# A change to a kernel

A Trainium2 kernel in raw Bass. Each change is traced through the code before it is run; then its result is given, and at the end why.

## The inputs

The reference program's inputs, by name, type and shape:

~~~text
x: float32 [4, 256, 256]
ctx_512: float32 [4, 256, 64]
L0_xattn_W0: float32 [8, 64, 32]
L0_xattn_a_self0: float32 [8, 32]
L0_xattn_a_neigh0: float32 [8, 32]
L0_xattn_b0: float32 [8, 32]
L0_xattn_W1: float32 [8, 256, 32]
L0_xattn_a_self1: float32 [8, 32]
L0_xattn_a_neigh1: float32 [8, 32]
L0_xattn_b1: float32 [8, 32]
L0_ffn_w_router: float32 [256, 8]
L0_ffn_w_gate: float32 [8, 256, 512]
L0_ffn_w_up: float32 [8, 256, 512]
L0_ffn_w_down: float32 [8, 512, 256]
L1_xattn_Wq: float32 [64, 64]
L1_xattn_Wk: float32 [64, 64]
L1_xattn_gamma_raw: float32 []
L1_ffn_ln1_w: float32 [256]
L1_ffn_ln2_w: float32 [256]
L1_ffn_Wq: float32 [256, 4096]
L1_ffn_Wk: float32 [256, 512]
L1_ffn_Wv: float32 [256, 512]
L1_ffn_Wo: float32 [4096, 256]
L1_ffn_Wr: float32 [256, 32]
L1_ffn_expert_bias: float32 [32]
L1_ffn_Wg: float32 [32, 256, 128]
L1_ffn_Wu: float32 [32, 256, 128]
L1_ffn_Wd: float32 [32, 128, 256]
L1_ffn_Wsg: float32 [256, 128]
L1_ffn_Wsu: float32 [256, 128]
L1_ffn_Wsd: float32 [128, 256]
~~~

## The kernel

This version passes the check below. Parts that the changes do not touch are left out, as marked.

~~~python
from contextlib import ExitStack
import numpy as np
import concourse.bass as bass
from concourse import mybir
P = 128
B, N, D = 4, 256, 256
T = B * N // P
NT = N // P
HC = D // P
FC = 64
GH, GO = 8, 32
E0, I0, K0 = 8, 512, 2
E1, I1, K1 = 32, 128, 8
TOPK = int(N * 0.3)
NH, KV, HD = 32, 4, 128
REP = NH // KV
EPS = 1e-5
MASK = 1e10
NEG = 0.2
ROW = 32
TR = ROW + 2 * GH
QUAD = 4
PAD = 16
RING = 6
O_RING = 6
SLOTS = B * N * K0
TILES = (SLOTS + E0 * (P - 1)) // P
GU = HC * I0
WROW = 3 * GU
ROUND = float(2 ** 23)
F32 = mybir.dt.float32
F32R = mybir.dt.float32r
BF16 = mybir.dt.bfloat16
I32 = mybir.dt.int32
ALU = mybir.AluOpType
ACT = mybir.ActivationFunctionType
X = mybir.AxisListType.X
def split_product(pe, out, lhs, rhs, first, last):
    pe.matmul(out, lhs[0], rhs[0], start=first, stop=False)
    pe.matmul(out, lhs[0], rhs[1], start=False, stop=False)
    return pe.matmul(out, lhs[1], rhs[0], start=False, stop=last)
def bcast(ap, where, count):
    return ap.unsqueeze(where).to_broadcast(
        list(ap.shape[:where]) + [count] + list(ap.shape[where:]))
class Chain:
    def __init__(self, eng, sem):
        self.eng, self.sem, self.n = eng, sem, 0
    def link(self, ins):
        self.n += 1
        ins.then_inc(self.sem, 1)
        self.eng.wait_ge(self.sem, self.n)
    def restart(self):
        self.eng.sem_clear(self.sem)
        self.n = 0
EARLY = ((0, 0), (1, 0), (2, 0), (0, 1), (1, 1), (2, 1), (3, 0), (3, 1))
AHEAD = 3
def expert_steps(eng, steps, body):
    for s in range(AHEAD, len(EARLY)):
        body(s, s % 4)
    turns = (steps - len(EARLY) - 1) // 4
    with eng.Fori(0, turns) as i:
        for m in range(4):
            body(i * 4 + (len(EARLY) + m), m)
    for s in range(len(EARLY) + 4 * turns, steps):
        body(s, s % 4)
def build(nc, x, ctxT, W0, W1, a_self0, a_neigh0, a_self1, a_neigh1, b01,
          w_router, w_gate, w_up, w_down, WqT, WkT, gamma, ln1, ln2, Wq, Wk, Wv, Wo, Wr, ebias,
          Wg, Wu, Wd, ident_in, ind_in, rope_q, rope_k, causal_in, before_in, out):
    with ExitStack() as ctx:
        def sb(name, shape, dt=F32):
            return ctx.enter_context(nc.sbuf_tensor(name, shape, dt))
        def sem(name):
            return ctx.enter_context(nc.semaphore(name))
        bank = [ctx.enter_context(nc.psum_tensor(f"bank{i}", [P, 512], F32)) for i in range(8)]
        xs = sb("xs", [P, T, D])
        actT = sb("actT", [P, HC, B * N])
        norm = sb("norm", [P, T, D])
# ... lines 78 to 102 left out
        padded = sb("padded", [P, T, 16])
        kept = sb("kept", [P, T, 16])
        rtop = sb("rtop", [P, T, 8])
        wt1 = sb("wt1", [P, E1 + 1, T])
        wr0 = sb("wr0", [P, HC, E0])
# ... lines 108 to 110 left out
        slot = sb("slot", [P, K0, T], I32)
        w_tok = sb("w_tok", [P, K0, T])
# ... lines 113 to 116 left out
        adj = flat(norm).rearrange("p (a u n) -> p a u n", a=B, u=NT)
# ... lines 118 to 121 left out
        hgT = flat(norm)[:, 0:2 * I0].rearrange("p (a c n) -> p a c n", a=2, c=I0 // P)
        x1T = route[:].rearrange("p a t e -> p (a t e)")[:, 0:2 * HC * N].rearrange("p (a c n) -> p a c n", a=2, c=HC)
        early = ctx.enter_context(ExitStack())
        def sb_early(name, shape, dt=F32):
            return early.enter_context(nc.sbuf_tensor(name, shape, dt))
# ... lines 127 to 133 left out
        first_use = early.enter_context(ExitStack())
        qkT = first_use.enter_context(nc.sbuf_tensor("qkT", [FC, 2, B * N], F32))
        ind_f = first_use.enter_context(nc.sbuf_tensor("ind_f", [TR, GH, P + PAD], F32))
        first_use.close()
        alphaT = sb_early("alphaT", [P, 2, QUAD, NT, N])
        w0 = sb_early("w0", [FC, D])
        w1 = sb_early("w1", [P, HC, D])
        bT = sb_early("bT", [P, 2, HC])
        bT1 = sb_early("bT1", [P, 2, HC])
        wst0 = sb_early("wst0", [FC, TR])
        wst1 = sb_early("wst1", [P, HC, TR])
        ind = sb_early("ind", [TR, GH, P + PAD], F32R)
        st_parts = sb_early("st_parts", [TR, 2, N], F32R)
        edge_min = sb_early("edge_min", [P, RING, 2])
        neg_rstd = sb_early("neg_rstd", [P, T])
        one_w = sb_early("one_w", [P, GO])
        g_scale = sb_early("g_scale", [P, N])
        g_out = sb_early("g_out", [P, 2, N])
        g_exp = sb_early("g_exp", [P, N])
        g_pos = sb_early("g_pos", [P, 2, N])
        w_all = sb_early("w_all", [P, E0, 3, GU])
        early.close()
        wq_g = sb("wq_g", [P, HC, REP * HD])
        wk_g = sb("wk_g", [P, HC, HD])
        nought = sb("nought", [P, 2 * D], BF16)
        sparse = ctx.enter_context(ExitStack())
        def sb_sparse(name, shape, dt=F32):
            return sparse.enter_context(nc.sbuf_tensor(name, shape, dt))
        xg = sb_sparse("xg", [P, 3, D])
        xgT = sb_sparse("xgT", [P, 2, HC, P])
        gact = sb_sparse("gact", [P, 2, I0])
        hid = sb_sparse("hid", [P, 2, I0])
        yg = sb_sparse("yg", [P, 3, D])
# ... lines 167 to 173 stand in the diff
        ends = sb_sparse("ends", [P, TILES, E0])
        owner = sb_sparse("owner", [P, TILES])
        w_at = sb_sparse("w_at", [P, TILES], I32)
        last = sb_sparse("last", [P, 2, T])
        sparse.close()
        actT_r = sb("actT_r", [P, 2, HC, B * N], F32R)
        parts = ctx.enter_context(ExitStack())
        def sb_parts(name, shape, dt=F32R):
            return parts.enter_context(nc.sbuf_tensor(name, shape, dt))
        gate_r = sb_parts("gate_r", [P, 2, 2, HC, I1])
        up_r = sb_parts("up_r", [P, 2, 2, HC, I1])
        down_r = sb_parts("down_r", [P, 2, 2, I1 // P, D])
        hidT = sb_parts("hidT", [P, 2, 2, I1 // P, 512])
        gate_0 = sb_parts("gate_0", [P, 2, HC, I1])
        up_0 = sb_parts("up_0", [P, 2, HC, I1])
        down_0 = sb_parts("down_0", [P, 2, I1 // P, D])
        silu = sb_parts("silu", [P, 2, 512], F32)
        hidf = sb_parts("hidf", [P, 2, 512], F32)
        parts.close()
        wqk_r = sb("wqk_r", [P, 2, 2, HC, (REP + 1) * HD], F32R)
        swap = sb("swap", [P, 2, 512])
        o_ring = sb("o_ring", [P, O_RING, 2, N], F32R)
        gathered = ctx.enter_context(ExitStack())
        gathered.enter_context(nc.sbuf_tensor("first_wo", [P, 2, REP, D], F32))
        ytok = gathered.enter_context(nc.sbuf_tensor("ytok", [P, K0, T, D], F32))
        gathered.close()
        wo_r = sb("wo_r", [P, 2, 2, REP, D], F32R)
        rot_c = sb("rot_c", [P, 2, 512])
        rot_s = sb("rot_s", [P, 2, 512])
        qT = flat(norm).rearrange("p (a n) -> p a n", a=4)
        prob = sb("prob", [P, 4, 3 * P])
        pmin = sb("pmin", [P, 4, 2])
        psum_ = sb("psum_", [P, 4, 2])
        pinv = sb("pinv", [P, 4, 2])
        probT = sb("probT", [P, 2, 3 * P])
        norm2 = sb("norm2", [P, T // 2, D])
        ms = sb("ms", [P, T])
        rms = sb("rms", [P, T])
        wo_g = sb("wo_g", [P, REP, D])
        gate_w = sb("gate_w", [P, 2, HC, I1])
        up_w = sb("up_w", [P, 2, HC, I1])
        down_w = sb("down_w", [P, 2, I1 // P, D])
        x_rows = nc.dram_tensor("x_rows", (TILES * P, D), F32, kind="Internal").ap()
        y_rows = nc.dram_tensor("y_rows", (TILES * P, D), F32, kind="Internal").ap()
        S = {n: sem(n) for n in (
            "x_in", "ident_in", "const_in", "gat_in", "gat1_in", "sim_in", "w_all_in", "before_in",
            "zero_out", "xg_in0", "xg_in1", "xg_in2", "y_out0", "y_out1", "y_out2",
            *(f"tok_in{t}" for t in range(T)),
            "att_in", "wqk_in", "wv_in", "wo_in", "moe_in0", "moe_in1",
# ... lines 223 to 229 stand in the diff
            "st_ready", "feat_ready", "feat_copied", "st_copied", "adj_ready",
            "adj_bias", "z_ready", "z_copied", "z_rest", "z_pool", "z_dve", "edge_done", "alpha_done", "alphaT_ready",
            "alphaT_act", "alphaT_dve", "av_done", "g_norm", "g_max", "g_exps", "g_elu",
            "x1_ready", "x1_added",
            "rstd_done", "norm_done", "normT_ready", "normT_copied",
            "aT_ready", "aT_used", "tok_var", "tok_sd", "x3_var", "x3_sd",
            "logit_ready", "rexp_done", "rmax_done", "sq_done", "ms_done", "rms_done", "norm2_done", "norm2T_ready", "x3_added",
            "gu1", "silu1", "hid1", "down1", "acc1", "whi1", "wlo1", "hidf1", "hidh1", "actT_hi", "actT_lo",
            "wqk_hi", "wqk_lo", "wo_hi", "wo_lo",
            "q_ready", "q_swapped", "q_taken", "q_sin", "q_rot",
            "s_ready", "s_shift", "p_exp", "p_inv", "p_norm", "pT_ready", "pT_copied",
            "o_ready", "o_high", "o_copied", "o_used", "wo_added", "nought_set",
            "out_done")}
        expert_in = {1: (S["moe_in0"], S["moe_in1"])}
        mix = {
            1: dict(E=E1 + 1, IC=I1 // P, scale=1.0, wt=wt1, gu=S["gu1"], silu=S["silu1"],
                    hid=S["hid1"], down=S["down1"], acc=S["acc1"], whi=S["whi1"], wlo=S["wlo1"],
                    hidf=S["hidf1"], hidh=S["hidh1"], src=(Wg, Wu, Wd)),
        }
        ROUNDS = 2 * B
        UNITS = GH
        QUADS = GH // QUAD
        ALL = ROUNDS * UNITS
        ALLQ = ROUNDS * QUADS
        LAST = ALL + 11
        def starts_in(k, lead):
            r, off = divmod(k + lead, UNITS)
            return r if off == 0 and 1 <= r < ROUNDS else None
        def quad_at(k, lag):
            j, off = divmod(k - lag - 9, QUAD)
            return j if off == 0 and 0 <= j < ALLQ else None
        def round_at(k, lag):
            r, off = divmod(k - lag, UNITS)
# ... lines 263 to 268 left out
        Q_BANK, S_BANK, PT_BANK, O_BANK, W_BANK = bank[0:2], bank[2:4], bank[4], bank[5], bank[6:8]
# ... lines 270 to 283 left out
        def turn2_bank(t):
            return (Q_BANK[0], Q_BANK[1], bank[1], bank[3])[t // 2][:, t % 2 * D:t % 2 * D + D]
        def logit_bank(half):
            return (Q_BANK[0] if half == 0 else bank[6])[:, 0:T // 2 * E1].rearrange("p (t e) -> p t e", t=T // 2)
# ... lines 288 to 297 left out
        def turn_bank(t):
            return (W_BANK[t] if t < 2 else bank[2 + t]) if t < 4 else Q_BANK[jobs_ahead(list(ROWS_AT)[t // 2 - 2]) % 2][:, t % 2 * D:t % 2 * D + D]
        def norm_rows(t):
            return norm[:, t, :] if t < 4 else norm2[:, t - 4, :]
# ... lines 302 to 312 left out
        def _(sp):
# ... lines 314 to 334 left out
            for e in range(E0):
# ... lines 336 to 350 left out
            def load_experts(which):
                m = mix[which]
                for e in range(2):
                    load_expert(which, e, e)
                pairs = (m["E"] - 2) // 2
                with sp.Fori(0, pairs) as i:
                    for par in range(2):
                        e = i * 2 + (2 + par)
                        sp.wait_ge(m["wlo"], e * 3 - 3)
                        sp.sem_inc(S["sp_held"])
                        load_expert(which, e, par)
                for e in range(2 + 2 * pairs, m["E"]):
                    sp.wait_ge(m["wlo"], 3 * e - 3)
                    load_expert(which, e, e % 2)
            def load_queries(g):
                sp.dma_start(wq_g[:], Wq.rearrange("(c p) n -> p c n", p=P)[
                    :, :, g * REP * HD:(g + 1) * REP * HD]).then_inc(S["wqk_in"], 16)
                sp.dma_start(wk_g[:], Wk.rearrange("(c p) n -> p c n", p=P)[
                    :, :, g * HD:(g + 1) * HD]).then_inc(S["wqk_in"], 16)
            def load_values(g):
                sp.dma_start(wv_g[:, g % 2], Wv.rearrange("(c p) n -> p c n", p=P)[
                    :, :, g * HD:(g + 1) * HD]).then_inc(S["wv_in"], 16)
            sp.wait_ge(S["x1_added"], B)
            sp.dma_start(rq[:], rope_q).then_inc(S["att_in"], 16)
            sp.dma_start(rk[:], rope_k).then_inc(S["att_in"], 16)
            sp.dma_start(before[:], before_in).then_inc(S["before_in"], 16)
            load_queries(0)
            for g in range(2):
                load_values(g)
            def load_rows(j):
                if j >= 3:
                    sp.wait_ge(S["xg_turned"], j - 2)
                sp.dma_start(xg[:, j % 3, :], x_rows[j * P:j * P + P, :]).then_inc(S[f"xg_in{j % 3}"], 16)
            def store_rows(j):
                sp.wait_ge(S["y_copied"], j + 1)
                sp.dma_start(y_rows[j * P:j * P + P, :], yg[:, j % 3, :]).then_inc(S[f"y_out{j % 3}"], 16)
            sp.wait_ge(S["rows_out"], 16 * K0 * T)
            for j in range(3):
                load_rows(j)
            for j in range(TILES):
                store_rows(j)
                if j + 3 < TILES:
                    load_rows(j + 3)
                if j == 11:
                    sp.wait_ge(S["wqk_lo"], len(WQK_PARTS))
                    load_queries(1)
            def load_output(g):
                sp.dma_start(wo_g[:], Wo.rearrange("(g r p) n -> g p r n", g=KV, p=P)[g]).then_inc(S["wo_in"], 16)
            sp.wait_ge(S["tok_in3"], 16 * K0)
            load_output(0)
            for g in range(1, KV):
                if g >= 2:
                    sp.wait_ge(S["wqk_lo"], len(WQK_PARTS) * g)
                    load_queries(g)
                    sp.wait_ge(S["q_ready"], g * JOBS + 1)
                    load_values(g)
                sp.wait_ge(S["wo_lo"], REP // 2 * g)
                load_output(g)
            load_experts(1)
            for half in range(2):
                sp.wait_ge(mix[1]["acc"], 4 * E1 + 2 * half + 2)
                sp.dma_start(out.rearrange("b (u p) c -> p (b u) c", p=P)[:, 4 * half:4 * half + 4],
                             xs[:, 4 * half:4 * half + 4, :]).then_inc(S["out_done"], 16)
            sp.wait_ge(S["out_done"], 32)
        @block.tensor
# ... lines 416 to 421 stand in the diff
                                  start=True, stop=True).then_inc(S["qk_ready"], 1)
                pe.wait_ge(S["qk_copied"], 4)
                for t in range(T):
                    if t >= 4:
                        pe.wait_ge(S["sim_copied"], t - 3)
                    pe.matmul(bank[4 + t % 4][:, 0:N], qkT[:, 0, t * P:t * P + P],
                              qkT[:, 1, t // NT * N:t // NT * N + N], start=True, stop=True
                              ).then_inc(S["sim_ready"], 1)
            def graph_attention():
                FEAT, MISC, ZB, PTB, OB = bank[0], bank[1], bank[2:4], bank[4:6], bank[6:8]
                pe.wait_ge(S["wa_done"], 1)
                def sources(r):
                    layer, b = divmod(r, B)
                    if layer == 0:
                        return 1, lambda c: ctx_all[:, b * N:b * N + N]
                    return HC, lambda c: h1T[:, b, c, :]
                def prep(r):
                    if r >= B:
                        pe.wait_ge(S["g_elu"], QUADS * (r - B + 1))
                    if r >= 1:
                        pe.wait_ge(S["st_copied"], 2 * r)
                    ks, src = sources(r)
                    for c in range(ks):
                        mm = pe.matmul(MISC[0:TR, 0:N], wst0[:] if r < B else wst1[:, c, :], src(c),
                                       start=c == 0, stop=c == ks - 1)
                    mm.then_inc(S["st_ready"], 1)
                def features(r, nt):
                    if nt == 0 and r >= 1:
                        pe.wait_ge(S["feat_copied"], r)
                    if nt == 0 and r >= B + 3:
                        pe.wait_ge(S["x1_added"], r - B - 2)
                    ks, src = sources(r)
                    for c in range(ks):
# ... lines 455 to 521 left out
            def turn_norm(which, w=None):
                for t in range(T + 2):
                    if t < T:
# ... lines 525 to 527 left out
                        for c in range(HC):
                            mm = pe.transpose(bank[t % 2][:, c * P:c * P + P], norm[:, t, c * P:c * P + P], ident[:])
                        mm.then_inc(S["normT_ready"], 1)
                    if w is not None and t >= 2:
                        E = w.shape[2]
                        pe.wait_ge(S["normT_copied"], which * T + t - 1)
                        for c in range(HC):
                            mm = pe.matmul(bank[2][:, (t - 2) * E:(t - 1) * E], actT[:, c, (t - 2) * P:(t - 1) * P],
# ... lines 536 to 538 left out
            GB, UB, DB = bank[0:2], bank[2:4], bank[4:8]
# ... lines 540 to 576 left out
                        [dw[:, r, 0, :] for r in range(2)], True, True)
                    if j % 2 == 1:
                        mm.then_inc(m["down"], 1)
            def turn2(t):
                pe.wait_ge(S["norm2_done"], t + 1)
                if t < 4:
                    pe.wait_ge(S["q_taken"], BLOCKS * JOBS - 1 + t // 2)
                else:
                    pe.wait_ge(mix[1]["hid"], 2)
                for c in range(HC):
                    mm = pe.transpose(turn2_bank(t)[:, c * P:c * P + P], norm2[:, t % 4, c * P:c * P + P], ident[:])
                mm.then_inc(S["norm2T_ready"], 1)
            def logits(half):
                pe.wait_ge(S["normT_copied"], 2 * T + 4 * half + 4)
                if half == 1:
                    pe.wait_ge(mix[1]["acc"], 4)
                for j in range(4):
                    t = 4 * half + j
                    for c in range(HC):
                        mm = pe.matmul(logit_bank(half)[:, j, :], actT[:, c, t * P:t * P + P], wr1[:, c, :],
                                       start=c == 0, stop=c == HC - 1)
                mm.then_inc(S["logit_ready"], 1)
            def mixture():
                steps = 2 * mix[1]["E"]
                def body(s, mod):
                    if not isinstance(s, int) or s + 1 < steps:
                        gate_up(s + 1, (mod + 1) % 4)
                    down(s, mod)
                down(0, 0)
                down(1, 1)
                for t in range(4, T):
                    turn2(t)
                down(2, 2)
                gate_up(3, 3)
# ... lines 611 to 625 stand in the diff
                ats = {}
                def turn_rows(j):
                    pe.wait_ge(S[f"xg_in{j % 3}"], 16 * (j // 3 + 1))
                    if j >= 2:
                        pe.wait_ge(S["xgT_copied"], j - 1)
                    for c in range(HC):
                        mm = pe.transpose(XB[:, j % 2 * D + c * P:j % 2 * D + c * P + P], xg[:, j % 3, c * P:c * P + P], ident[:])
                    mm.then_inc(S["xg_turned"], 1)
                def gate(j):
                    ats[j] = pe.value_load(w_at[0:1, j:j + 1], min_val=0, max_val=(E0 - 1) * WROW)
                    pe.wait_ge(S["xgT_copied"], j + 1)
                    if j >= 2:
                        pe.wait_ge(S["gact_done"], j - 1)
                    for c in range(HC):
                        mm = pe.matmul(GB[j % 2][:], xgT[:, j % 2, c, :], flat_w[:, bass.ds(ats[j] + c * I0, I0)],
                                       start=c == 0, stop=c == HC - 1)
                    mm.then_inc(S["gate_ready"], 1)
                def up(j):
                    if j >= 2:
                        pe.wait_ge(S["hid_done"], j - 1)
                    for c in range(HC):
                        mm = pe.matmul(UB[j % 2][:], xgT[:, j % 2, c, :], flat_w[:, bass.ds(ats[j] + (GU + c * I0), I0)],
                                       start=c == 0, stop=c == HC - 1)
                    mm.then_inc(S["up_ready"], 1)
                def turn_hidden(j):
                    pe.wait_ge(S["hid_done"], j + 1)
                    if j >= 1:
                        pe.wait_ge(S["hgT_copied"], j)
                    for c in range(I0 // P):
                        mm = pe.transpose(HB[:, c * P:c * P + P], hid[:, j % 2, c * P:c * P + P], ident[:])
                    mm.then_inc(S["hid_turned"], 1)
                def down(j):
                    pe.wait_ge(S["hgT_copied"], j + 1)
# ... lines 659 to 664 left out
                pe.wait_ge(S["w_all_in"], 16 * 3 * E0)
                pe.wait_ge(S["owner_done"], 1)
# ... lines 667 to 679 left out
            def symmetric():
                pe.wait_ge(S["sig_kept"], T)
                for t in range(T):
# ... lines 683 to 685 left out
                    for mt in range(NT):
                        mm = pe.transpose(bank[2 + t % 2][:, mt * P:mt * P + P],
# ... lines 688 to 806 left out
        def _(act):
# ... lines 808 to 810 left out
            def graph_attention():
                FEAT, ZB, PTB = bank[0], bank[2:4], bank[4:6]
# ... lines 813 to 865 left out
            def gates(s, mod):
# ... lines 867 to 870 left out
                act.activation(silu[:, mod % 2, :], bank[mod % 2][:], ACT.Silu, scale=m["scale"]).then_inc(m["silu"], 1)
# ... lines 872 to 901 left out
            def sparse_mixture():
                GB, XB, HB, YB = bank[0:2], bank[4], bank[5], bank[6:8]
# ... lines 904 to 1022 left out
            def similarity():
                act.wait_ge(S["sim_in"], 48)
                act.activation(gam[:, 1:2], gam[:, 0:1], ACT.Sigmoid).then_inc(S["gam_done"], 1)
                for j in range(2):
                    for half in range(2):
                        act.wait_ge(S["qk_ready"], 2 * j + half + 1)
                        act.activation(qkT[:, j, 512 * half:512 * half + 512], bank[4 + 2 * j + half][0:FC, :], ACT.Copy
                                       ).then_inc(S["qk_copied"], 1)
                for t in range(T):
                    act.wait_ge(S["sim_ready"], t + 1)
                    act.activation(sim[:, t, :], bank[4 + t % 4][:, 0:N], ACT.Copy).then_inc(S["sim_copied"], 1)
# ... lines 1034 to 1044 left out
            act.activation(route[:, 0, :, 0:E0], route[:, 0, :, 0:E0], ACT.Exp).then_inc(S["rexp_done"], 1)
# ... lines 1046 to 1062 left out
        def _(pool):
# ... lines 1064 to 1070 left out
            bias(0)
            for k in range(ALL):
                if k % 2:
                    pool.wait_ge(S["z_copied"], k + 1)
                    if k >= 2:
                        pool.wait_ge(S["z_pool"], k // 2)
                    pool.tensor_scalar(rest[:], alpha[:, k % RING, :], 1.0 / NEG - 1.0, 0.0, ALU.mult, ALU.min
                                       ).then_inc(S["z_rest"], 1)
                    pool.wait_ge(S["z_rest"], k // 2 + 1)
                    pool.tensor_tensor(alpha[:, k % RING, :], alpha[:, k % RING, :], rest[:], ALU.add
                                       ).then_inc(S["z_pool"], 1)
                if (r := starts_in(k, 4)) is not None and r < B:
                    bias(r)
            def low_parts(e, par=None):
                m = mix[1]
                first = isinstance(e, int) and e in (0, 3)
                par = e % 2 if isinstance(e, int) else par
                for j, (w, r) in enumerate(((gate_w[:, par], gate_0[:] if first else gate_r[:, par]),
                                            (up_w[:, par], up_0[:] if first else up_r[:, par]),
                                            (down_w[:, par], down_0[:] if first else down_r[:, par]))):
                    pool.wait_ge(m["whi"], e * 3 + (j + 1))
                    pool.tensor_tensor(r[:, 1], w, r[:, 0].bitcast(F32), ALU.subtract).then_inc(m["wlo"], 1)
            def later_low_parts():
                m = mix[1]
                low_parts(3)
                pairs = (m["E"] - 4) // 2
                with pool.Fori(0, pairs) as i:
                    for par in range(2):
                        low_parts(i * 2 + (4 + par), par)
                for e in range(4 + 2 * pairs, m["E"]):
                    low_parts(e)
            pool.wait_ge(S["zero_out"], 16 * TILES)
            pool.wait_ge(S["slot_done"], 1)
            for k in range(K0):
                for t in range(T):
                    pool.indirect_dma_start(
                        out=x_rows, out_offset=bass.IndirectOffsetOnAxis(ap=slot[:, k, t:t + 1], axis=0),
                        in_=norm[:, t, :], in_offset=None).then_inc(S["rows_out"], 16)
            def low_weights(g, p):
                n = len(WQK_PARTS) * g + p + 1
                src = wk_g[:] if p == 0 else wq_g[:, :, 2 * HD * (p - 1):2 * HD * p]
                pool.wait_ge(S["wqk_hi"], n)
                pool.tensor_tensor(wqk_r[:, g % 2, 1, :, WQK_PARTS[p]], src,
                                   wqk_r[:, g % 2, 0, :, WQK_PARTS[p]].bitcast(F32), ALU.subtract).then_inc(S["wqk_lo"], 1)
            def inverse_rms(p):
                sl = slice(2 * p, 2 * p + 2)
                pool.wait_ge(S["sq_done"], 2 * p + 2)
                pool.tensor_scalar(ms[:, sl], ms[:, sl], EPS, None, ALU.add).then_inc(S["ms_done"], 1)
                pool.wait_ge(S["ms_done"], p + 1)
                pool.tensor_tensor(rms[:, sl], ms[:, sl], minus_half[:], ALU.pow).then_inc(S["rms_done"], 1)
            def low_outputs(g, p):
                pool.wait_ge(S["wo_hi"], REP // 2 * g + p + 1)
                pool.tensor_tensor(wo_r[:, g % 2, 1, 2 * p:2 * p + 2], wo_g[:, 2 * p:2 * p + 2],
                                   wo_r[:, g % 2, 0, 2 * p:2 * p + 2].bitcast(F32), ALU.subtract).then_inc(S["wo_lo"], 1)
            def sines(n, blk, i):
                if i == 0:
                    return
                m = turned(blk, i)
                tab = rk if i == 1 else rq
                pool.wait_ge(S["q_swapped"], m + 1)
                if m >= 2:
                    pool.wait_ge(S["q_rot"], m - 1)
                pool.tensor_tensor(rot_s[:, m % 2].rearrange("p (b n) -> p b n", b=2),
                                   swap[:, m % 2].rearrange("p (b n) -> p b n", b=2),
                                   bcast(tab[:, 1, :], 1, 2), ALU.mult).then_inc(S["q_sin"], 1)
            for p in range(len(WQK_PARTS)):
                low_weights(0, p)
            pool.wait_ge(S["sig_done"], T)
            pool.wait_ge(S["gam_half"], 1)
            pool.tensor_scalar(sig.rearrange("p t n -> p (t n)"), sig.rearrange("p t n -> p (t n)"), gam[:, 2:3], None, ALU.mult
                               ).then_inc(S["sig_scaled"], 1)
            def add_second(b, k):
                ts = (NT * b, NT * b + 1)
                done = 2 * NT * (b - 2) + NT * k
                for t in ts:
                    pool.wait_ge(S[f"tok_in{t}"], 16 * K0)
# ... lines 1147 to 1193 left out
            for t in range(T):
                for k in range(K0):
                    pool.indirect_dma_start(
                        out=ytok[:, k, t, :], out_offset=None, in_=y_rows,
                        in_offset=bass.IndirectOffsetOnAxis(ap=slot[:, k, t:t + 1], axis=0)).then_inc(S[f"tok_in{t}"], 16)
# ... lines 1199 to 1225 left out
        def _(dve):
# ... lines 1227 to 1258 left out
            def graph_attention():
                FEAT, MISC, PTB, OB = bank[0], bank[1], bank[4:6], bank[6:8]
# ... lines 1261 to 1312 left out
                                             ALU.min, ALU.add).then_inc(S["g_elu"], 1)
                def add_x1(r):
                    b = r - B
                    rows = xs[:, NT * b:NT * b + NT, :].rearrange("p u c -> p (u c)")
                    dve.wait_ge(S["x1_ready"], b + 1)
                    dve.tensor_tensor(rows, FEAT[:], rows, ALU.add).then_inc(S["x1_added"], 1)
                neighbours(0)
                prep(0)
                prepare_second()
                for k in range(LAST):
                    if 0 <= k - 2 < ALL:
                        edges(k - 2)
                    if 0 <= k - 1 < ALL and (k - 1) % 2 == 0:
                        leak(k - 1)
                    if 0 <= k - 5 < ALL and copied_by_dve(k - 5):
                        copy_T(k - 5)
                    if (r := starts_in(k, 6)) is not None and r < B:
                        neighbours(r)
                    if (r := starts_in(k, 4)) is not None:
                        prep(r)
                    if (j := quad_at(k, 1)) is not None:
                        divide(j)
                    if (j := quad_at(k, 2)) is not None:
                        elu(j)
                    if (r := round_at(k, 18)) is not None:
                        add_x1(r)
                chain.restart()
                dve.wait_ge(S["x1_added"], B)
            def router0():
                R = lambda j: route[:, j, :, 0:E0]
                logits = bank[2][:, 0:T * E0].rearrange("p (t e) -> p t e", t=T)
                dve.wait_ge(S["logit_ready"], 1)
                chain.link(dve.tensor_reduce(rcol[:, 0, :], logits, X, ALU.max))
                dve.tensor_tensor(R(0), logits, bcast(rcol[:, 0, :], 2, E0), ALU.subtract).then_inc(S["rmax_done"], 1)
# ... lines 1347 to 1353 stand in the diff
                chain.link(dve.engine_nop())
                chain.link(dve.memset(rtop[:, :, K0:8], -1.0))
# ... lines 1356 to 1366 stand in the diff
                chain.link(dve.tensor_scalar(tiles, count, ROUND, None, ALU.subtract))
                chain.link(dve.tensor_tensor_scan(end, ones[:, 0:E0], tiles, 0.0, ALU.mult, ALU.add))
                chain.link(dve.tensor_tensor(start, end, tiles, ALU.subtract))
# ... lines 1370 to 1376 stand in the diff
                dve.scalar_tensor_tensor(slot[:, 1, :], last[:, 1, :], -1.0, last[:, 0, :], ALU.add, ALU.subtract
                                         ).then_inc(S["slot_done"], 1)
                chain.link(dve.tensor_tensor(ends[:], bcast(before[:, P:P + TILES], 2, E0), bcast(end, 1, TILES), ALU.is_ge))
                chain.link(dve.tensor_reduce(owner[:], ends[:], X, ALU.add))
                dve.tensor_scalar(w_at[:], owner[:], float(E0 - 1), float(WROW), ALU.min, ALU.mult).then_inc(S["owner_done"], 1)
                for k, test in enumerate((ALU.is_equal, ALU.not_equal)):
                    chain.link(dve.tensor_tensor(pick[:], rank, bcast(last[:, 0, :], 2, E0), test))
                    chain.link(dve.tensor_tensor(pick[:], pick[:], weight, ALU.mult))
                    chain.link(dve.tensor_reduce(w_tok[:, k, :], pick[:], X, ALU.add))
            def router1(half, part):
                ts = slice(4 * half, 4 * half + 4)
                R = lambda j: route[:, j, ts, :]
                if part == 0:
                    dve.wait_ge(S["rexp_done"], 2 + half)
                    chain.link(dve.tensor_scalar(R(0), R(0), 1.0, None, ALU.add))
                    chain.link(dve.reciprocal(R(0), R(0)))
                    chain.link(dve.tensor_tensor(R(1), R(0), bcast(eb[:], 1, T // 2), ALU.add))
                    for t in range(4 * half, 4 * half + 4):
                        ins = dve.max(rtop[:, t, :], route[:, 1, t, :])
                    chain.link(ins)
                    return
                for t in range(4 * half, 4 * half + 4):
                    ins = dve.match_replace(route[:, 2, t, :], rtop[:, t, :], route[:, 1, t, :], -3.0e38)
                chain.link(ins)
                chain.link(dve.tensor_tensor(R(3), R(2), R(1), ALU.not_equal))
                chain.link(dve.tensor_tensor(R(4), R(3), R(0), ALU.mult))
                chain.link(dve.tensor_reduce(rcol[:, 0, ts], R(4), X, ALU.add))
                chain.link(dve.reciprocal(rcol[:, 1, ts], rcol[:, 0, ts]))
                dve.memset(wt1[:, E1, ts], 1.0)
                chain.link(dve.tensor_tensor(wt1[:, 0:E1, ts].rearrange("p e t -> p t e"), R(4),
                                             bcast(rcol[:, 1, ts], 2, E1), ALU.mult))
            def keep_top(t, r):
                rounds = TOPK // 8
                if r == 0:
# ... lines 1411 to 1419 left out
            def sparse_mixture():
                UB = bank[2:4]
# ... lines 1422 to 1437 left out
            DB = bank[4:8]
            def multiply(s, mod):
# ... lines 1440 to 1444 left out
                dve.tensor_tensor(hidf[:, qp, :], silu[:, qp, :], bank[2 + qp][:], ALU.mult).then_inc(m["hidf"], 1)
# ... lines 1446 to 1498 left out
            def normalised(which, subtract, src=xs):
                for t in range(T):
                    if subtract:
                        ins = layer_norm_tile(norm[:, t, :], t, src)
                    else:
                        ins = dve.tensor_scalar(norm[:, t, :], xs[:, t, :], rstd[:, t:t + 1], None, ALU.mult)
# ... lines 1505 to 1509 left out
            def copy_norm(which, t):
                dve.wait_ge(S["normT_ready"], which * T + t + 1)
                dve.tensor_copy(actT[:, :, t * P:t * P + P], bank[t % 2][:, 0:D].rearrange("p (c n) -> p c n", c=HC)
                                ).then_inc(S["normT_copied"], 1)
            def learned():
                for t in range(T):
                    dve.wait_ge(S["aT_ready"], t + 1)
                    dve.tensor_tensor(x3[:, t, :], bank[2 + t % 2][:, 0:N], sig[:, t, :], ALU.add).then_inc(S["aT_used"], 1)
# ... lines 1518 to 1521 left out
            def gather(t):
                dve.wait_ge(S[f"tok_in{t}"], 16 * K0)
                for k in range(K0):
                    dve.scalar_tensor_tensor(xs[:, t, :], ytok[:, k, t, :], w_tok[:, k, t:t + 1], xs[:, t, :],
                                             ALU.mult, ALU.add).then_inc(S["tok_added"], 1)
                    dve.wait_ge(S["tok_added"], K0 * t + k + 1)
# ... lines 1528 to 1654 left out
                    if 0 <= k < AU:
                        shift(k)
                    if 0 <= k - 4 < AU:
                        low_out(k - 4)
                    if 0 <= k - 1 < AU:
                        normalise(k - 1)
                    if (q := job_in(k, 2)) is not None:
                        rotate(*q)
                    if (q := job_in(k, 1)) is not None:
                        cosines(*q)
                    if 0 <= k - 6 < AU:
                        add_out(k - 6)
                    for job, at in ((measure, 6), (mix_learned, 8), (measure_mixed, 11)):
                        if k in (at, at + 5):
                            job(2 + (k - at) // 5)
                    if k == 22:
                        split_activations(1, slice(512, 1024), 3)
                    if k in (10, 12, 14, 16):
                        residual((k - 10) // 2)
                    if k == AU - 4:
                        split_activations(2, slice(0, 512), 4)
                    if k in (AU - 2, AU - 1):
                        router1(0, k - (AU - 2))
                    if k in (AU + 1, AU + 3):
                        multiply((k - AU - 1) // 2, (k - AU - 1) // 2)
            dve.memset(eps[:, 1:2], EPS * EPS)
            dve.memset(eps[:, 0:1], EPS).then_inc(S["zero_done"], 1)
            prepare_vectors()
            dve.wait_ge(S["x_in"], 16)
            statistics(xs)
            inverses(0)
            graph_attention()
            statistics(xs)
# ... lines 1688 to 1693 stand in the diff
            chain.link(dve.tensor_scalar(gam[:, 3:4], gam[:, 1:2], -1.0, 1.0, ALU.mult, ALU.add))
            dve.wait_ge(S["sig_done"], T)
            sparse_mixture()
            learned()
            into_attention()
            attention()
            mixture()
def kernel(**inputs):
    import concourse.bacc as bacc
    from concourse.bass_utils import run_bass_kernel_spmd
    a = {k: np.asarray(v) for k, v in inputs.items()}
    flat = lambda name: a[name].reshape(-1)
    heads_last = lambda w: np.transpose(w, (1, 0, 2)).reshape(w.shape[1], -1)
    pos = np.arange(N, dtype=np.float32)
    inv = (1.0 / 10000.0 ** (np.arange(0, HD, 2, dtype=np.float32) / HD)).astype(np.float32)
    ang = (pos[:, None] * inv[None, :]).astype(np.float32).T
    cos, sin = np.cos(ang), np.sin(ang)
    rope_k = np.stack([np.concatenate([cos, cos]), np.concatenate([-sin, sin])], 1).astype(np.float32)
    rope_q = (rope_k * np.float32(-1.0 / np.sqrt(HD))).astype(np.float32)
    causal = np.zeros((P, 2 * P), np.float32)
    causal[:, P:] = np.triu(np.full((P, P), 1e9, np.float32), 1)
    before = np.zeros((P, P + TILES), np.float32)
    before[:, :P] = np.triu(np.ones((P, P), np.float32), 1)
    before[:, P:] = np.arange(TILES, dtype=np.float32)
    ind = np.zeros((TR, GH, P + PAD), np.float32)
    for h in range(GH):
        ind[[h, ROW + h], h, :P] = -1.0
        ind[[GH + h, ROW + GH + h], h, P:] = -1.0
    arrays = dict(
        x=a["x"], ctxT=np.transpose(a["ctx_512"], (2, 0, 1)),
        W0=heads_last(a["L0_xattn_W0"]), W1=heads_last(a["L0_xattn_W1"]),
        a_self0=flat("L0_xattn_a_self0"), a_neigh0=flat("L0_xattn_a_neigh0"),
        a_self1=flat("L0_xattn_a_self1"), a_neigh1=flat("L0_xattn_a_neigh1"),
# ... lines 1727 to 1736 left out
        before_in=before)
# ... lines 1738 to 1747 left out
~~~

## The check

Each version is built for the chip and then run in the instruction-level simulator with its race detector on. The run must end, and the outputs must be finite and agree with the reference within bounds. A version can fail by a data race, a semaphore race, a deadlock, NaN or inf, wrong values, a read of memory that it has not written, or a refusal by the build. The simulator fills memory that was never written with NaN and refuses most reads of bytes that still belong to an earlier tile.

## Change 1, to the kernel above

~~~diff
--- before.py
+++ after.py
@@ -167,7 +167,10 @@
         sb_sparse("ahead", [P, 2 * HC * (REP + 1) * HD])
         before = sb_sparse("before", [P, P + TILES])
         ones = sb_sparse("ones", [P, P])
-        chosen = sb_sparse("chosen", [P, T, E0])
+        marks = sb_sparse("marks", [P, E0, T + 1])
+        earlier = sb_sparse("earlier", [P, E0, T + 1])
+        same_e = sb_sparse("same_e", [P, E0, T + 1])
+        chosen = marks[:].rearrange("p e t -> p t e")[:, 0:T, :]
         spread = sb_sparse("spread", [P, 3, T, E0])
         pick = sb_sparse("pick", [P, T, E0])
         tally = sb_sparse("tally", [P, 4, E0])
@@ -223,7 +226,7 @@
             "dve_held", "pe_held", "pool_held", "sp_held",
             "dve_chain", "pool_chain", "act_chain",
             "zero_done", "wa_done", "sd_done", "row_zeroed",
-            "chosen_done", "count_ready", "slot_done", "owner_done", "rows_out",
+            "chosen_done", "earlier_done", "count_ready", "slot_done", "owner_done", "rows_out",
             "xg_turned", "xgT_copied", "gate_ready", "up_ready", "gact_done", "hid_done",
             "hid_turned", "hgT_copied", "y_ready", "y_copied", "tok_added", "sig_kept", "sig_scaled", "gam_half", "rest_added", "tok_rms", "x3_rms", "tok_lead", "pow_base", "x3_mixed", "resid", "rest_scaled", "rest_blent",
             "qk_ready", "qk_copied", "sim_ready", "sim_copied", "sig_done", "gam_done",
@@ -416,6 +419,7 @@
         def _(pe):
             def similarity():
                 pe.wait_ge(S["sim_in"], 48)
+                pe.wait_ge(S["rows_out"], 16 * 6)
                 for j in range(2):
                     for half in range(2):
                         pe.matmul(bank[4 + 2 * j + half][0:FC, :], wqk[:, j, :], ctx_all[:, 512 * half:512 * half + 512],
@@ -611,15 +615,14 @@
                 logits(1)
                 expert_steps(pe, steps, body)
             def rank_slots():
-                marks = chosen[:].rearrange("p t e -> p (t e)")
                 pe.wait_ge(S["before_in"], 16)
                 pe.wait_ge(S["chosen_done"], 1)
-                pe.matmul(bank[3][:, 0:T * E0], before[:, 0:P], marks, start=True, stop=False)
-                for d in range(1, T):
-                    pe.matmul(bank[3][:, d * E0:T * E0], ones[:], marks[:, 0:(T - d) * E0], start=False, stop=d == T - 1)
-                for t in range(T):
-                    mm = pe.matmul(bank[3][:, T * E0:(T + 1) * E0], ones[:], chosen[:, t, :], start=t == 0, stop=t == T - 1)
-                mm.then_inc(S["count_ready"], 1)
+                pe.matmul(bank[3][:, 0:(T + 1) * E0].rearrange("p (t e) -> p t e", e=E0), before[:, 0:P],
+                          marks[:].rearrange("p e t -> p t e"), start=True, stop=False)
+                pe.wait_ge(S["earlier_done"], 1)
+                pe.matmul(bank[3][:, E0:(T + 1) * E0].rearrange("p (t e) -> p t e", e=E0), ones[:],
+                          earlier[:].rearrange("p e t -> p t e")[:, 0:T, :], start=False, stop=True
+                          ).then_inc(S["count_ready"], 1)
             def sparse_mixture():
                 GB, UB, XB, HB, YB = bank[0:2], bank[2:4], bank[4], bank[5], bank[6:8]
                 flat_w = w_all[:].rearrange("p e m n -> p (e m n)")
@@ -1347,7 +1350,6 @@
                 dve.wait_ge(S["rexp_done"], 1)
                 chain.link(dve.tensor_reduce(rcol[:, 1, :], R(0), X, ALU.add))
                 chain.link(dve.reciprocal(rcol[:, 2, :], rcol[:, 1, :]))
-                chain.link(dve.memset(padded[:], -1.0))
                 chain.link(dve.tensor_tensor(padded[:, :, 0:E0], R(0), bcast(rcol[:, 2, :], 2, E0), ALU.mult))
                 for t in range(T):
                     dve.max(rtop[:, t, :], padded[:, t, 0:8])
@@ -1356,11 +1358,14 @@
                 for t in range(T):
                     dve.match_replace(kept[:, t, :], rtop[:, t, :], padded[:, t, :], -2.0)
                 chain.link(dve.engine_nop())
-                dve.tensor_tensor(chosen[:], kept[:, :, 0:E0], padded[:, :, 0:E0], ALU.not_equal).then_inc(S["chosen_done"], 1)
+                dve.tensor_tensor(chosen, kept[:, :, 0:E0], padded[:, :, 0:E0], ALU.not_equal).then_inc(S["chosen_done"], 1)
                 dve.wait_ge(S["chosen_done"], 1)
+                flat2 = lambda a: a[:].rearrange("p e t -> p (e t)")
+                dve.tensor_tensor_scan(flat2(earlier), flat2(same_e), flat2(marks), 0.0, ALU.mult, ALU.add
+                                       ).then_inc(S["earlier_done"], 1)
                 weight, place, rank = (spread[:, j] for j in range(3))
                 count, tiles, end, start = (tally[:, j, :] for j in range(4))
-                dve.scalar_tensor_tensor(weight, chosen[:], 0.25, padded[:, :, 0:E0], ALU.mult, ALU.mult)
+                dve.scalar_tensor_tensor(weight, chosen, 0.25, padded[:, :, 0:E0], ALU.mult, ALU.mult)
                 dve.wait_ge(S["count_ready"], 1)
                 chain.link(dve.tensor_scalar(count, bank[3][:, T * E0:(T + 1) * E0], P / 2 - 0.5, 1.0 / P, ALU.add, ALU.mult))
                 chain.link(dve.tensor_scalar(count, count, ROUND, None, ALU.add))
@@ -1370,7 +1375,7 @@
                 chain.link(dve.scalar_tensor_tensor(
                     place, bcast(start, 1, T), float(P), bank[3][:, 0:T * E0].rearrange("p (t e) -> p t e", t=T),
                     ALU.mult, ALU.add))
-                chain.link(dve.scalar_tensor_tensor(rank, place, 1.0, chosen[:], ALU.add, ALU.mult))
+                chain.link(dve.scalar_tensor_tensor(rank, place, 1.0, chosen, ALU.add, ALU.mult))
                 dve.tensor_reduce(last[:, 0, :], rank, X, ALU.max)
                 chain.link(dve.tensor_reduce(last[:, 1, :], rank, X, ALU.add))
                 dve.tensor_scalar(slot[:, 0, :], last[:, 0, :], -1.0, None, ALU.add)
@@ -1688,6 +1693,10 @@
             inverses(1)
             normalised(0, True)
             dve.memset(ones[:], 1.0)
+            chain.link(dve.memset(marks[:, :, T:], 0.0))
+            chain.link(dve.memset(same_e[:], 1.0))
+            chain.link(dve.memset(same_e[:, :, 0:1], 0.0))
+            chain.link(dve.memset(padded[:], -1.0))
             router0()
             dve.wait_ge(S["gam_done"], 1)
             dve.tensor_scalar(gam[:, 2:3], gam[:, 1:2], 0.5, None, ALU.mult).then_inc(S["gam_half"], 1)
~~~

### Trace

1. The hunks in order.
 - Hunk 1: `chosen` [P,8,8] gives way to `marks`, `earlier`, `same_e`, each [P,8,9]; `chosen` becomes a view of `marks`.
 - Hunk 2: new semaphore `earlier_done`.
 - Hunk 3: PE `similarity()` gains `pe.wait_ge(S["rows_out"], 16 * 6)`.
 - Hunk 4: `rank_slots` drops from 16 matmuls to two, into bank[3] columns 0:72 and 8:72.
 - Hunk 5: the `padded` memset leaves `router0`.
 - Hunk 6: a scan writes `earlier`; `chosen[:]` becomes `chosen`.
 - Hunk 7: the same renaming in `rank`.
 - Hunk 8: memsets of `marks[:, :, T:]`, `same_e`, its column 0 and `padded`, before `router0()`.

2. Hunk 1, layout. T = 4·256/128 = 8 and TILES = 3064//128 = 23. Counted in floats from the start of `sparse`: xg 768, xgT 512, gact 1024, hid 1024, yg 768 end at 4096, and `ahead` takes 4608, to 8704. Then come before 151, ones 128, three times 72, spread 192, pick 64, tally 32, ends 184, owner 23, w_at 23, last 16, ending near 9733 where it was 9581. After `sparse.close()`, actT_r takes 0..4096 and wqk_r 4096..13312; its group 0 is exactly `ahead`. Does the growth of 608 bytes reach `swap` or `ytok`? `swap` starts at 13312, so no. Group 1 of wqk_r already covered all the small router buffers. The distance to `w_all` depends on early buffers whose declarations are left out, so that sum cannot be formed; growth is small.

3. Hunk 8, initial bytes. Who writes `marks` before its first read? Column T of each expert comes from `chain.link(dve.memset(marks[:, :, T:], 0.0))`, columns 0..7 from the `not_equal` through `chosen`. All 72 are written before the scan. `same_e` is set to 1.0, linked, and then column 0 to 0.0, linked; the two overlapping writes are ordered by the chain. The memsets follow `graph_attention()`, whose last line waits on `x1_added`, beside the existing `ones` memset. `earlier` is written in full by the scan.

4. Hunk 5. `padded` has 16 columns per t, and the multiply writes 0:8. The memset now comes ahead of `router0()` and is linked, so columns 8..15 hold -1.0 and the multiply overwrites the rest later. The chain counts links by itself. No wait was lost that another instruction needed, since the removed line carried only its own link.

5. Hunk 6, the scan by hand. State = same_e·state + marks, the argument form of the existing `end` scan. For e=0, t=0: 0·0 + m0. t=1: m0+m1. t=7: the sum of all eight. t=8: the same sum plus 0. For e=1, t=0 the factor 0 discards the previous expert's sum. `dve.wait_ge(S["chosen_done"], 1)` stands between the write of `marks` and the scan, so the same-engine read is safe. Later DVE instructions only read `chosen`.

6. Hunk 4, values. The first matmul gives block t the product before·marks[t], and block 8 gets 0. The second writes columns 8:72: block t gets ones·earlier[t-1], t = 1..8. Block 1 gets the counts of tile 0, block 4 those of tiles 0..3, block 8 the total of all tiles. That equals the old ranks and the old `count`. Block 0 rightly needs nothing more.

7. PSUM flags. The first has `start=True` and sets the bits of columns 0:72 in bank[3]; the second, with `start=False`, adds on 8:72. By the Trainium skill's PSUM page, a matmul without first_mm adds where the bit is set, and last_mm has no effect. The output is 288 bytes in one 2 KiB bank. DVE reads it after `count_ready`, attached to the second matmul; matmuls complete in order. PE reads `earlier` only after `earlier_done`, attached to the scan. The operands are F32 with free steps inside the partition, so legal.

8. Hunk 3, deadlock. `rows_out` rises only after Pool passes `slot_done`, which DVE gives after `count_ready`, which `rank_slots` gives. Is `rank_slots` ahead of `similarity` on PE? The calling lines are left out. `router0` is complete on DVE before `gam_done` is awaited, which agrees with that order and does not depend on similarity. The printed lines show no cycle.

9. Hunk 3, who meets 96? Pool issues 2·8 = 16 indirect DMAs back to back, each `.then_inc(S["rows_out"], 16)`, with no wait between them. Final value: 256. The old waiter, SP, takes `16 * K0 * T` = 256, which only all sixteen can reach. The new waiter takes 96. After issues 0..5 finish the value is 96; but issues 6..15 are in flight too. Six others, or parts of seven or more DMAs, can supply 96. The Trainium skill's DMA page says each DMA's engines finish independently and that a shared semaphore's threshold can be passed by a later DMA's increments before the earlier one has landed.

10. Could the one Pool queue make the increments ordered? The same page says completion is not ordered for DMAs through the same engine, and only the full increment tells that data landed. The kernel's own structure agrees: the `ytok` gathers, also on Pool's queue, use eight semaphores `tok_in0..7`, each awaited at its full 32; `xg_in` is split in three, and a reuse is issued only after `xg_turned`. Nothing of that sort guards the 96.

11. Does harmless use close it? `similarity` reads `wqk`, `ctx_all` and later `qkT`, none written by those scatters, so no data race or wrong value follows. The wait itself stays ambiguous: which increments meet it is undetermined, which is a semaphore race under the check.

12. Weighing. The ranking arithmetic, initial bytes and PSUM flags hold. The partial wait on sixteen unordered DMAs is the fault that remains, present on every schedule that reaches `similarity`. The forecast is a semaphore race on `rows_out`; the doubt is whether the detector treats one software queue's increments as ordered.

Verdict before the run: it fails with a semaphore race (chance of passing: 27 in 100).

### Result

The version failed with a semaphore race.

~~~text
SemaphoreRace: PE (I-1425) waits for semaphore $145 rows_out >= 96, which can be met by Pool (I-9900) (incremented it to 16), Pool (I-9903) (incremented it to 32), Pool (I-9906) (incremented it to 48), Pool (I-9909) (incremented it to 64), Pool (I-9912) (incremented it to 80), Pool (I-9915) (incremented it to 96) and also by Pool (I-9930) (incremented it to 176), Pool (I-9933) (incremented it to 192), Pool (I-9936) (incremented it to 208), Pool (I-9939) (incremented it to 224), Pool (I-9942) (incremented it to 240), Pool (I-9945) (incremented it to 256): on hardware the wait may pass after either.
~~~

## Trying a fix

Step 9 found this fault: the message's `PE (I-1425)` is the added wait for 96, its first six Pool increments end at 96, and its other six run from 176 to 256. The repair waits for `16 * K0 * T`, the only value that no subset of the sixteen scatters reaches.

~~~diff
--- before.py
+++ after.py
@@ -420,5 +420,5 @@
             def similarity():
                 pe.wait_ge(S["sim_in"], 48)
-                pe.wait_ge(S["rows_out"], 16 * 6)
+                pe.wait_ge(S["rows_out"], 16 * K0 * T)
                 for j in range(2):
                     for half in range(2):
~~~

All sixteen increments are needed for 256 and none follows, so no other set can meet the wait; `similarity()` still stays behind the scatters. Pool issues all sixteen without a wait between them, so a deadlock would need one outside the printed lines. Left are the race hidden behind the first message and the 608 bytes of growth against `w_all`, whose distance cannot be summed. Both look less likely than a pass. Chance of passing: 87 in 100.

The patched version passed the check.

The run confirms that the full total removes the race and that no second fault hid behind it; the patched version was not run on a chip. One phrase is false: "the only value that no subset of the sixteen scatters reaches". The full set reaches 256, and no smaller one does. The patch orders more than the change asked, giving up any overlap of `similarity()` with the last ten scatters.

## Why change 1 failed

The Trainium skill's DMA page gives the rule: on a shared semaphore a later DMA's increments can fill an earlier one's count. Before the change, SP's wait for the full total was the printed wait on `rows_out`, so no partial count mattered. On a chip an early pass would do no visible harm: the printed part of `similarity` reads nothing that the scatters into `x_rows` write, and the kernel above passes the check with no wait on `rows_out` there.

The trace in hindsight. The forecast was right. Step 9 decided it with the count of sixteen increments and the partial wait. Step 10 added the contrast with `tok_in0..7`, each awaited at 32, and step 11 separated the harmless data from the ambiguous wait.

Step 8 rested on left-out calling lines, and step 2 left the distance to `w_all` open. The patched version keeps the new buffers, the scan and the two matmuls, and its pass showed no fault in any of them in the simulator; it tested none of these hunks alone.

The result also answers the doubt of step 12: being issued from one software queue did not order the increments for the detector. A DMA's packets may be spread over several engines, and nothing is ordered across engines.

To carry over. When a change adds a wait for less than the full total of a semaphore that several DMAs in flight increment, check whether a later DMA could supply the count, even when all are issued from one queue.
